# A change to a kernel

A Trainium2 kernel in raw Bass. Each change is traced through the code before it is run; then its result is given, and at the end why.

## The inputs

From the reference program:

~~~python
kernel_name = 'mk_seq_preln_d1_jaxref_r4_89ed1e'
_drawn_inputs = setup_inputs
def setup_inputs(seed: int=0):
    np.random.seed(seed)
    _w = jnp.asarray
    def _L0_attn_setup():
        import jax, jax.numpy as jnp
        import numpy as np
        ALPHA = 1.2
        A = 1.0
        BANDWIDTH = 1.0
        D_INTRINSIC = 2
        SPHERE_RADIUS = 1.0
        NUM_HEADS = 16
        HIDDEN = 256
        HEAD_DIM = HIDDEN // NUM_HEADS
        EPS = 1e-07
        def _l2norm(t):
            n = jnp.sqrt(jnp.sum(t * t, axis=-1, keepdims=True))
            return t / jnp.maximum(n, 1e-12)
        key = jax.random.key(seed)
        k1, k2, k3, k4, k5 = jax.random.split(key, 5)
        B, S = (2, 512)
        scale = 0.02
        return {'x': jax.random.normal(k1, (B, S, HIDDEN), dtype=jnp.float32), 'w_qkv': jax.random.normal(k2, (3 * HIDDEN, HIDDEN), dtype=jnp.float32) * scale, 'b_qkv': jnp.zeros((3 * HIDDEN,), dtype=jnp.float32), 'w_out': jax.random.normal(k3, (HIDDEN, HIDDEN), dtype=jnp.float32) * scale, 'b_out': jnp.zeros((HIDDEN,), dtype=jnp.float32)}
    _L0_attn_in = _L0_attn_setup()
    def _L0_ffn_setup():
        import jax, jax.numpy as jnp
        import numpy as np
        TOP_K = 2
        key = jax.random.key(seed)
        ks = jax.random.split(key, 8)
        B, S, D = (2, 512, 256)
        N_r, N_s = (16, 2)
        u = jax.random.normal(ks[0], (B, S, D), dtype=jnp.float32)
        centroids = jax.random.normal(ks[1], (N_r, D), dtype=jnp.float32)
        expert_biases = jnp.zeros((N_r,), dtype=jnp.float32)
        Wr = jax.random.normal(ks[2], (N_r, D, D), dtype=jnp.float32) * (1.0 / np.sqrt(D))
        br = jax.random.normal(ks[3], (N_r, D), dtype=jnp.float32) * 0.01
        Ws = jax.random.normal(ks[4], (N_s, D, D), dtype=jnp.float32) * (1.0 / np.sqrt(D))
        bs = jax.random.normal(ks[5], (N_s, D), dtype=jnp.float32) * 0.01
        return {'u': u, 'centroids': centroids, 'expert_biases': expert_biases, 'Wr': Wr, 'br': br, 'Ws': Ws, 'bs': bs}
    _L0_ffn_in = _L0_ffn_setup()
    _d = {'L0_attn_x': _L0_attn_in['x'], 'L0_attn_w_qkv': _L0_attn_in['w_qkv'], 'L0_attn_b_qkv': _L0_attn_in['b_qkv'], 'L0_attn_w_out': _L0_attn_in['w_out'], 'L0_attn_b_out': _L0_attn_in['b_out'], 'L0_ffn_centroids': _L0_ffn_in['centroids'], 'L0_ffn_expert_biases': _L0_ffn_in['expert_biases'], 'L0_ffn_Wr': _L0_ffn_in['Wr'], 'L0_ffn_br': _L0_ffn_in['br'], 'L0_ffn_Ws': _L0_ffn_in['Ws'], 'L0_ffn_bs': _L0_ffn_in['bs']}
    _x0 = _d['L0_attn_x']
    _d['L0_attn_x'] = jax.random.normal(jax.random.fold_in(jax.random.key(seed), 1), (2, 2048, 256), dtype=_x0.dtype)
    del _x0
    return _d
def setup_inputs(seed=0):
    import zlib
    import numpy as np
    out = dict(_drawn_inputs(seed))
    spreads = {'L0_attn_b_qkv': (0.0, 0.1),
     'L0_attn_b_out': (0.0, 0.1),
     'L0_ffn_expert_biases': (0.0, 0.8)}
    factors = {'L0_attn_w_qkv': 8.0, 'L0_ffn_br': 8.0, 'L0_ffn_bs': 8.0}
    for name, (base, spread) in spreads.items():
        noise = np.random.default_rng([zlib.crc32(name.encode()), seed]).standard_normal(out[name].shape)
        drawn = base * np.exp(spread * noise) if base else spread * noise
        out[name] = jnp.asarray(drawn.astype(out[name].dtype))
    for name, factor in factors.items():
        out[name] = (out[name] * factor).astype(out[name].dtype)
    return out
~~~

## The kernel

This version passes the check below. Parts that the changes do not touch are left out, as marked.

~~~python
import concourse.bass as bass
from concourse import mybir
from contextlib import ExitStack
def pre_ln_arccos_attention_moe_kernel(nc, x, w_qkv, b_qkv, w_out, b_out, centroids, expert_biases,
# ... lines 5 to 10 stand in the diff
    B, S, D = x.shape
    P = 128
    HD = 16
    H = D // HD
    NH = B * H
    KT = S // P
    BT = KT // 2
    NB = 2 * NH
    KC = D // P
    NR = Wr.shape[0]
    NS = Ws.shape[0]
    G = 4
    NG = B * S // (G * P)
    GPB = NG // B
# ... lines 25 to 27 left out
    POWER = -2.0 - 1.2
    LN_EPS = 1e-5
    TINY = 1e-12
    x_rows = x.rearrange("b s d -> (b s) d")
    out_rows = out.rearrange("b s d -> (b s) d")
# ... lines 33 to 38 stand in the diff
    expert_w = nc.dram_tensor("expert_w", (NC, P, KC, 2 * D), fp32, kind="Internal").ap()
    ctx = ExitStack()
    with ctx:
# ... lines 42 to 45 left out
        def sem(name):
            return ctx.enter_context(nc.semaphore(name))
        X = sb("X", [P, 2, BT, S], fp32)
        V = sb("V", [P, NH, KT, HD], fp32)
        stacks = sb("stacks", [P, 2, 2, S], bf16)
        vp = sb("vp", [P, BT, 32], fp32)
        ncol = sb("ncol", [P, BT], fp32)
# ... lines 53 to 59 stand in the diff
        order = sb("order", [P, NR], fp32)
        rows2 = sb("rows2", [P, 2, D], fp32)
# ... lines 62 to 64 left out
        small2 = sb("small2", [P, 256], fp32)
        ident = sb("ident", [P, P], fp32)
        identb = sb("identb", [P, P], bf16)
# ... lines 68 to 71 left out
        def carve(dims, dt=fp32, parts=P):
            n = 1
            for d in dims:
                n *= d
            words = n if dt == fp32 else n // 2
            v = flat[0:parts, at[0]:at[0] + words]
            at[0] += words
            assert at[0] <= 2 * BT * S
            if dt != fp32:
                v = v.bitcast(dt)
            if len(dims) == 1:
                return v
            names = "abcd"[:len(dims)]
            return v.rearrange("p (" + " ".join(names) + ") -> p " + " ".join(names),
                               **{m: d for m, d in zip(names, dims)})
# ... lines 87 to 93 stand in the diff
        xin = [carve([G, D]) for _ in range(2)]
        xn = [carve([G, D]) for _ in range(2)]
        xn_t = [carve([KC, GT]) for _ in range(2)]
        sq = [carve([2 * D]) for _ in range(2)]
# ... lines 98 to 119 left out
        b_in = sem("b_in")
        bias_ok = sem("bias_ok")
# ... lines 122 to 146 left out
        parts_out = [sem(f"parts_out{m}") for m in range(2)]
# ... lines 148 to 150 left out
        def wait(engine, semaphore, value):
            if not isinstance(value, int) or value > 0:
                engine.wait_ge(semaphore, value)
        held = sem("held")
# ... lines 155 to 162 stand in the diff
            bank = banks[i % 2]
            if i < 6:
                return w_t[:, :, i * P:(i + 1) * P], bank[:, 0:KC * P].rearrange("p (k n) -> p k n", k=KC)
            if i == 6:
                return wo_t[:, :, :], bank.rearrange("p (k n) -> p k n", k=KC)
            return cen_t[:, :, :], bank[:, 0:KC * NR].rearrange("p (k n) -> p k n", k=KC)
        def on(stage, k, j):
            if real(k, j):
                stage(k, j)
# ... lines 172 to 183 stand in the diff
                for _ in range(times):
                    sp.dma_start(stacks[row:row + HD, 0, buf, :],
# ... lines 186 to 195 stand in the diff
            for c in range(4):
                for p in range(3):
                    dst = qk_parts[c // 2, p, bass.ds((k // (GPB // 2)) * H + c % 2 * 8, 8), :,
                                   bass.ds((k % (GPB // 2)) * 2 * GT + m * GT, GT)]
                    sp.dma_start(dst, parts_t[m][:, p * 4 + c, :]).then_inc(parts_out[m], 16)
        with nc.Block() as block:
            @block.gpsimd
            def _(pool):
# ... lines 204 to 214 left out
                nc.gpsimd.memset(vp[:, :, :], 0.0).then_inc(made, 1)
                pool.wait_ge(made, 7)
                for m in (ident, identb):
                    nc.gpsimd.affine_select(out=m[:, :], in_=m[:, :], compare_op=ALU.not_equal, fill=1.0,
                                            base=0, pattern=[[-1, P]], channel_multiplier=1).then_inc(made, 1)
                nc.gpsimd.memset(vp[:, :, 17:18], 1.0).then_inc(made, 1)
# ... lines 221 to 226 stand in the diff
                    wait(pool, low_ok, t - 1)
                    nc.gpsimd.tensor_tensor(rest[j % 2], qn[j % 2], parts[j % 4][:, 0, :],
                                            ALU.subtract).then_inc(rest_ok, 1)
# ... lines 230 to 237 left out
                def slot(k, j):
                    if j % G == 0 and real(k, j + 2 * G):
                        next_rows(k, j // G + 2)
                    on(remainder, k, j - 1)
                    on(low, k, j - 2)
                slots(pool, slot)
            @block.sync
            def _(sp):
                for m in range(2):
# ... lines 247 to 253 stand in the diff
                    sp.dma_start(dst, src).then_inc(e_in, 16)
# ... lines 255 to 268 stand in the diff
                    act.wait_ge(w_ps, i + 1)
                    dst, src = weight_piece(i)
                    nc.scalar.activation(dst, src, ACT.Copy).then_inc(w_sb[0], 1)
# ... lines 272 to 305 left out
                def slot(k, j):
                    on(evacuate, k, j - 4)
                    on(squares, k, j)
                    on(norms, k, j)
                    on(high, k, j - 1)
                    on(middle, k, j - 2)
                    if j % G == G - 1 and real(k, j + G + 1):
                        deviations(k, j // G + 2)
                    if j % G == 2 and real(k, j + G - 2):
                        copies(k, j // G + 1)
# ... lines 316 to 320 left out
            def _(dve):
# ... lines 322 to 378 left out
                def slot(k, j):
                    on(biased, k, j)
                    on(evacuate, k, j - 4)
                    on(sums, k, j)
                    q = j % G
                    if q < 2 and real(k, j + G - q):
                        centre(k, j // G + 1, q * G // 2, (q + 1) * G // 2)
# ... lines 386 to 398 stand in the diff
                    nc.vector.tensor_copy(dst, src).then_inc(w_sb[1], 1)
# ... lines 400 to 405 left out
            def _(pe):
# ... lines 407 to 458 left out
                def slot(k, j):
                    on(parts_rows, k, j - 4)
                    on(project, k, j)
                    if j % G == 2 and real(k, j + G - 2):
                        rows_t(k, j // G + 1)
                rows_t(0, 0)
                slots(pe, slot)
                pe.wait_ge(b3_in, 48)
        nc.disable_value_cache = True
        ps_sum = banks[0]
# ... lines 469 to 474 stand in the diff
        first_act = sem("first_act")
# ... lines 476 to 479 left out
        sums_ok = sem("sums_ok")
        atan_ok = sem("atan_ok")
        log2_ok = sem("log2_ok")
        score_ok = sem("score_ok")
        nc_ok = sem("nc_ok")
        vp_ok = sem("vp_ok")
# ... lines 486 to 489 left out
        LAST = NB // 4 - 1
        SIDE = (LAST + 1) // 2
# ... lines 492 to 507 left out
        def small(*dims):
# ... lines 509 to 511 left out
            v = small2[:, cut[0]:cut[0] + n]
            cut[0] += n
            return v.rearrange("p (a d) -> p a d", a=2) if dims else v
        s_stat, s_mean = small(6), small(2)
# ... lines 516 to 521 stand in the diff
        en_in = sem("en_in")
        en_sum = sem("en_sum")
# ... lines 524 to 550 left out
        LOG_PIECES = ((0, 4), (4, 8))
        HALF_PIECES = ((0, 2), (2, 4), (4, 6), (6, 8))
# ... lines 553 to 558 stand in the diff
        scl = carve([256])
        raw = carve([KC, GT])
# ... lines 561 to 592 left out
        ps_y, ps_u, ps_l, ps_g = banks[3], banks[4], banks[5], banks[6]
        ps_l = ps_l[:, 0:NR]
# ... lines 595 to 621 left out
        def clips(n, i):
            if isinstance(n, int) and n == 1:
                return PER * ((BT if i < EARLY else 2 * BT) + i + 1)
            return n * 2 * BT * PER + PER * (i + 1)
        def mults(n, i):
            if isinstance(n, int) and n == 0:
# ... lines 628 to 640 stand in the diff
            for m in range(4):
                emit(SIDE, m, "tail")
            with engine.Fori(SIDE + 1, LAST) as k:
                for m in range(4):
                    emit(k, m, "tail")
            for m in range(4):
                emit(LAST, m, "tail")
        def expert(k, m):
# ... lines 649 to 654 stand in the diff
            return isinstance(k, int) and 4 * k + m == NB - 1
        with nc.Block() as block:
            @block.sync
            def _(sp):
# ... lines 659 to 703 left out
                def side_after(k, m):
                    side_chunks(k, m)
                    if m == 3:
# ... lines 707 to 712 stand in the diff
                        side_before(k, m)
                    if beside == "weights":
                        if isinstance(k, int) and k == 0:
                            for e, dst in enumerate((e_nat[:, :, :], e_other)):
                                sp.dma_start(dst, Ws[e].rearrange("(c p) d -> p c d", p=P)).then_inc(en_in, 16)
# ... lines 718 to 723 stand in the diff
                        for c in range(NC):
                            sp.dma_start(we_t[c], expert_w[c, :, :, 0:D if c == NC - 1 else 2 * D]).then_inc(t_in, 16)
                        for dst, row in sum_rows:
                            for own, q in sum_halves:
                                sp.dma_start(dst[own:own + 4 * (H - 1), :],
                                             head_out[H:NH - 1, :, row, q].rearrange("h j s -> (h j) s")).then_inc(t_sums, 16)
# ... lines 730 to 752 left out
                    if beside == "weights":
                        hold(sp, et_ok, expert(k, m) + 1)
                        if isinstance(k, int) and k == 0:
                            dst = expert_w[NC - 1, :, :, 0:D]
                        else:
# ... lines 758 to 768 stand in the diff
                def cosines(dst, m, i, q0, n):
                    buf = m // 2 % 2
                    keys = (m % 2 * BT + i) * P
# ... lines 772 to 806 left out
                def side_work(k, m):
                    t2 = k - SIDE
                    if m == 0:
                        pe.wait_ge(side_attn, t2 + 1)
                        for h in range(2):
                            dst = ps_misc[:, h * D:(h + 1) * D]
# ... lines 813 to 819 stand in the diff
                        for h in range(2):
                            for c in range(KC):
                                mm = nc.tensor.transpose(ps_misc[:, (h * KC + c) * P:(h * KC + c + 1) * P],
                                                         side_u[:, h, c * P:(c + 1) * P], ident[:, :])
                        mm.then_inc(side_u_ps, 1)
                        pe.wait_ge(side_ut, t2 + 1)
                        for h in range(2):
# ... lines 827 to 833 stand in the diff
                        for h in range(2):
                            mm = nc.tensor.transpose(ps_misc[0:NX, h * P:(h + 1) * P], gate2[:, h, :], ident[:, :])
# ... lines 836 to 841 stand in the diff
                    else:
                        pe.wait_ge(en_in, (expert(k, m) + 2) * 16)
                    for kc in range(KC):
                        for oc in range(KC):
                            mm = nc.tensor.transpose(ps_misc[:, (kc * KC + oc) * P:(kc * KC + oc + 1) * P],
                                                     e_nat[:, oc, kc * P:(kc + 1) * P], ident[:, :])
                    mm.then_inc(et_ps, 1)
                def emit(k, m, beside):
# ... lines 850 to 866 left out
                    if beside == "tail" and not starts(k, m) and not ends(k, m):
                        side_work(k, m)
# ... lines 869 to 874 stand in the diff
                        side_chunk(k, c, h)
                    if beside == "weights":
                        weights(k, m)
# ... lines 878 to 890 left out
            def _(dve):
# ... lines 892 to 899 left out
                def mult(k, m, i):
                    n = 4 * k + m
                    first = mults(n, i) - PER
                    for piece, (a, b) in enumerate(HALF_PIECES):
                        if i == a:
                            dve.wait_ge(half_ok, n * len(HALF_PIECES) + piece + 1)
                    for j in range(PER):
# ... lines 907 to 925 stand in the diff
                def link(ins):
                    steps[0] = steps[0] + 1
                    ins.then_inc(side_step, 1)
# ... lines 929 to 999 left out
                def side_work(k, m):
                    if m == 0:
                        side_residual(k)
                    if m == 1:
# ... lines 1004 to 1009 stand in the diff
                        dve.wait_ge(en_in, 32)
                        nc.vector.tensor_tensor(e_nat[:, :, :], e_nat[:, :, :], e_other, ALU.add).then_inc(en_sum, 1)
                    dve.wait_ge(et_ps, expert(k, m) + 1)
                    wait(dve, et_out, expert(k, m) * 16)
                    nc.vector.tensor_scalar(e_t, ps_misc.rearrange("p (k n) -> p k n", k=KC),
                                            1.0 / NS if shared else 1.0, None, ALU.mult).then_inc(et_ok, 1)
                def emit(k, m, beside):
                    todo = halves(m) if beside == "tail" else []
                    if ends(k, m):
                        for c, h in todo:
# ... lines 1020 to 1026 stand in the diff
                    if m % 2 == 1:
                        head = 2 * k + m // 2
                        dve.wait_ge(sum_ps, (head + 1) * KT)
                        wait(dve, head_stored, head * 16)
                        nc.vector.tensor_copy(evac[:, :], ps_sum).then_inc(sum_ok, 1)
                    if beside == "tail" and not starts(k, m):
                        if m == 0:
                            steps[0] = SCALE_STEPS + (k - SIDE) * PAIR_STEPS
                        side_work(k, m)
# ... lines 1036 to 1044 stand in the diff
                        side_gather(k, c, h)
                    if beside == "weights":
                        weights(k, m)
# ... lines 1048 to 1063 left out
            def _(pool):
                def square(k, m, i):
                    pool.wait_ge(cos_ok, clips(4 * k + m, i))
                    own = X[:, m % 2, i, :]
                    nc.gpsimd.tensor_tensor(own, own, own, ALU.mult).then_inc(square_ok, 1)
                def emit(k, m, beside):
# ... lines 1070 to 1075 stand in the diff
                    nc.gpsimd.tensor_tensor(own, own, own, ALU.mult).then_inc(first_pool, 1)
                for i in range(BT):
# ... lines 1078 to 1080 left out
            def _(act):
# ... lines 1082 to 1089 left out
                def halves(k, m):
# ... lines 1091 to 1095 left out
                    for a, b in HALF_PIECES:
                        own = tiles(m, a, b)
                        nc.scalar.activation(own, own, ACT.Sigmoid, scale=-0.5).then_inc(half_ok, 1)
                def angles(k, m):
                    n = 4 * k + m
                    for a, b in ATAN_PIECES:
# ... lines 1102 to 1108 stand in the diff
                    own = tiles(m, 0, BT)
                    nc.scalar.activation(own, own, ACT.Ln, bias=theta_c, scale=-2.0).then_inc(log2_ok, 1)
                    act.wait_ge(log2_ok, n + 1)
                    if ends(k, m):
                        act.wait_ge(vp_ok, n * len(EXP_PIECES))
                        for a, b in LAST_PIECES:
                            for i in range(a, b):
                                own = X[:, m % 2, i, :]
                                ins = nc.scalar.activation(own, own, ACT.Exp, scale=POWER, accum_out=ncol[:, i:i + 1])
# ... lines 1118 to 1127 stand in the diff
                        act.wait_ge(side_log, k - SIDE + 1)
                        nc.scalar.activation(s_inv, s_log, ACT.Exp, scale=-0.5).then_inc(side_inv, 1)
                    if beside == "tail" and m == 2:
                        act.wait_ge(side_l_ok, k - SIDE + 1)
                        nc.scalar.activation(s_exp, s_exp, ACT.Exp).then_inc(side_exp, 1)
                    if has(k, m + 1):
                        logs(k, m + 1)
                        halves(k, m + 1)
                        angles(k, m + 1)
                def first_square(i):
                    act.wait_ge(cos_ok, clips(0, i))
                    own = X[:, 0, i, :]
                    nc.scalar.activation(own, own, ACT.Square).then_inc(first_act, 1)
                def first_logs(i):
                    if i in POOL_FIRST:
                        act.wait_ge(first_pool, POOL_FIRST.index(i) + 1)
                    else:
# ... lines 1145 to 1150 stand in the diff
                first_square(2)
# ... lines 1152 to 1170 left out
        l_ps = sem("l_ps")
# ... lines 1172 to 1187 left out
        with nc.Block() as block:
# ... lines 1189 to 1246 left out
                def emit(k):
                    last = isinstance(k, int) and k == GPB - 1
                    if not last:
                        hold(sp, attn_ok, k * G + G)
                        load_sums(k + 1)
                        load_scales(k + 1)
                    for j in range(G):
                        if j == G - 2 and not last:
                            hold(sp, x1_ok, (k + 1) * G)
                            load_x(k + 1)
                        store(k, j)
                blocks(sp, emit)
            @block.tensor
            def _(pe):
# ... lines 1261 to 1277 left out
                def u_rows(k, j):
# ... lines 1279 to 1281 left out
                    for c in range(KC):
                        mm = nc.tensor.transpose(ps_u[:, c * P:(c + 1) * P], u[:, c * P:(c + 1) * P], ident[:, :])
                    mm.then_inc(u_ps, 1)
                def logits(k, j):
                    t = k * G + j
                    pe.wait_ge(ut_ok, t + 1)
# ... lines 1288 to 1294 stand in the diff
                    wait(pe, gt_ok, t)
                    nc.tensor.transpose(ps_gt[0:6 * NX, 0:P], gate_p[j % 2].rearrange("p a e -> p (a e)"),
                                        identb[:, :]).then_inc(g_ps, 1)
                def experts(k, j, c):
                    wait(pe, e_ok, (k * G + j) * STEPS + (-4, -2, -1, 2, 4, 6, 8, 10, 12)[c])
# ... lines 1300 to 1313 left out
                def emit(k):
                    for j in range(G):
                        nk, nj = (k, j + 1) if j < G - 1 else (k + 1, 0)
                        more = not final(k, j)
                        if more:
                            y(nk, nj)
                        for c in range(3):
                            experts(k, j, c)
                        if isinstance(k, int) and k == 0 and j == 0:
                            gates(0, 0)
                        if more:
                            u_rows(nk, nj)
                        for c in range(3, 5):
                            experts(k, j, c)
                        if more:
                            logits(nk, nj)
                        for c in range(5, 9):
                            experts(k, j, c)
                        if more:
                            gates(nk, nj)
# ... lines 1334 to 1356 left out
                def emit(k):
                    for j in range(G):
                        if not final(k, j):
                            tile(*((k, j + 1) if j < G - 1 else (k + 1, 0)))
# ... lines 1361 to 1462 left out
                def emit(k):
                    if not isinstance(k, int) or k:
                        count[0] = start + k * per[0]
                    for j in range(G):
                        nk, nj = (k, j + 1) if j < G - 1 else (k + 1, 0)
                        more = not final(k, j)
                        if more:
                            residual(nk, nj)
                        gather(k, j, 0)
                        gather(k, j, 1)
                        if more:
                            centred(nk, nj)
                        gather(k, j, 2)
                        gather(k, j, 3)
                        gather(k, j, 4)
                        if more:
                            highest(nk, nj)
                        gather(k, j, 5)
                        if more:
                            choose(nk, nj)
                        for c in range(6, 9):
                            gather(k, j, c)
                        if not (isinstance(k, int) and k == GPB - 1) and j < G - 1:
                            scaled(k + 1, j)
                            if j == G - 2:
                                scaled(k + 1, j + 1)
                    if isinstance(k, int) and k == 0:
                        per[0] = count[0] - start
# ... lines 1491 to 1511 left out
~~~

## The check

Each version is built for the chip and then run in the instruction-level simulator with its race detector on. The run must end, and the outputs must be finite and agree with the reference within bounds. A version can fail by a data race, a semaphore race, a deadlock, NaN or inf, wrong values, a read of memory that it has not written, or a refusal by the build. The simulator fills memory that was never written with NaN and refuses most reads of bytes that still belong to an earlier tile.

## Change 1, to the kernel above

~~~diff
--- before.py
+++ after.py
@@ -5,6 +5,7 @@
                                        Wr, br, Ws, bs, out):
     fp32 = mybir.dt.float32
     bf16 = mybir.dt.bfloat16
+    i32 = mybir.dt.int32
     ALU = mybir.AluOpType
     ACT = mybir.ActivationFunctionType
     AX = mybir.AxisListType
@@ -33,6 +34,7 @@
     qk_parts = nc.dram_tensor("qk_parts", (2, 3, NH, HD, S), bf16, kind="Internal").ap()
     head_out = nc.dram_tensor("head_out", (NH, 4, 32, 512), fp32, kind="Internal").ap()
     row_scale = nc.dram_tensor("row_scale", (NH, 4, 512), fp32, kind="Internal").ap()
+    v_park = nc.dram_tensor("v_park", (KT, P, D), fp32, kind="Internal").ap()
     NE = NR + 1
     NC = (NE + 1) // 2
     NX = NR + NS
@@ -53,7 +55,7 @@
         evac = sb("evac", [P, 512], fp32)
         wo_t = sb("wo_t", [P, KC, D], fp32)
         cen_t = sb("cen_t", [P, KC, NR], fp32)
-        NBIAS = D + NR
+        NBIAS = 4 * D + NR
         bias3 = sb("bias3", [3, NBIAS], bf16)
         ones3 = sb("ones3", [3, P], bf16)
         be_rows = sb("be_rows", [NX, D], fp32)
@@ -87,7 +89,8 @@
         psum = pb("psum", [P, 8, 512], fp32)
         banks = [psum[:, i, :] for i in range(8)]
         w_nat = carve([6, D])
-        w_t = carve([KC, 3 * D])
+        late = V[:, NH // 2:NH, :, :].rearrange("p a b c -> p (a b c)")
+        w_t = late[:, 0:KC * 3 * D].rearrange("p (k n) -> p k n", k=KC)
         bias_b = carve([3 * D])
         bias_row = carve([NBIAS], parts=1)
         bias_part = [carve([NBIAS], bf16, parts=1) for _ in range(3)]
@@ -155,8 +158,9 @@
         def hold(engine, semaphore, value):
             engine.wait_ge(semaphore, value)
             engine.sem_inc(held, 1)
-        TURNS = NG // 2
-        NT = NG * G
+        TURNS = GPB // 2
+        NT = GPB * G
+        assert TURNS == 2
         def real(k, j):
             return not isinstance(k, int) or 0 <= 2 * G * k + j < NT
         def weight_piece(i):
@@ -172,12 +176,9 @@
         def slots(engine, slot):
             for j in range(2 * G):
                 slot(0, j)
-            with engine.Fori(1, TURNS - 1) as k:
-                for j in range(2 * G):
-                    slot(k, j)
             for j in range(2 * G + 4):
                 slot(TURNS - 1, j)
-        def load_stacks(sp, k, h):
+        def load_queries(sp, k, h):
             head, buf = 2 * k + h, h % 2
             row = 0
             for part, times in ((0, 3), (1, 3), (2, 2)):
@@ -186,10 +187,15 @@
                                  qk_parts[0, part, bass.ds(head, 1), :, :].rearrange("o d s -> (o d) s")
                                  ).then_inc(stack_in, 16)
                     row += HD
+        def load_keys(sp, k, h):
+            head, buf = 2 * k + h, h % 2
             for row, n in ((0, 3), (3, 3), (6, 2)):
                 sp.dma_start(stacks[row * HD:(row + n) * HD, 1, buf, :],
                              qk_parts[1, 0:n, bass.ds(head, 1), :, :].rearrange("p o d s -> (p o) d s")
                              ).then_inc(stack_in, 16)
+        def load_stacks(sp, k, h):
+            load_queries(sp, k, h)
+            load_keys(sp, k, h)
         def store_parts(sp, k, m):
             hold(sp, pt0_ok, (2 * k + m) * G + G)
             hold(sp, pt1_ok, (2 * k + m) * G + G)
@@ -221,6 +227,13 @@
                 for e in range(NR):
                     nc.gpsimd.memset(order[:, e:e + 1], float(NR - e)).then_inc(made, 1)
                 nc.gpsimd.memset(gate2[:, :, NR:NX], 1.0 / NS).then_inc(made, 1)
+                pool.wait_ge(b_in, 48)
+                for i in range(3):
+                    nc.gpsimd.tensor_copy(bias_part[i], bias_row).then_inc(bias_ok, 1)
+                    pool.wait_ge(bias_ok, 2 * i + 1)
+                    if i < 2:
+                        nc.gpsimd.tensor_tensor(bias_row, bias_row, bias_part[i], ALU.subtract).then_inc(bias_ok, 1)
+                        pool.wait_ge(bias_ok, 2 * i + 2)
                 def remainder(k, j):
                     t = 2 * G * k + j
                     pool.wait_ge(hi_ok, t + 1)
@@ -247,7 +260,7 @@
                     sp.sem_inc(parts_out[m], 1)
                 sp.dma_start(w_nat, w_qkv.rearrange("(c p) d -> p c d", p=P)).then_inc(w_in, 16)
                 sp.dma_start(bias_b, b_qkv.rearrange("(a n) -> a n", a=1).broadcast_to([P, 3 * D])).then_inc(bb_in, 16)
-                for a, b, src in ((0, D, b_out), (D, NBIAS, expert_biases)):
+                for a, b, src in ((0, 3 * D, b_qkv), (3 * D, 4 * D, b_out), (4 * D, NBIAS, expert_biases)):
                     sp.dma_start(bias_row[:, a:b], src.rearrange("(a n) -> a n", a=1)).then_inc(b_in, 16)
                 for dst, src in ((wo_nat, w_out.rearrange("(c p) d -> p c d", p=P)), (cen_nat, centroids),
                                  (be_rows[0:NR, :], br), (be_rows[NR:NX, :], bs)):
@@ -255,14 +268,8 @@
                 sp.wait_ge(bias_ok, 5)
                 for i in range(3):
                     sp.dma_start(bias3[i:i + 1, :], bias_part[i]).then_inc(b3_in, 16)
-                half = TURNS // 2
-                for g in range(NG - 1):
+                for g in range(GPB - 1):
                     store_parts(sp, g // 2, g % 2)
-                    if g == 2 * half:
-                        for m in range(2):
-                            sp.wait_ge(parts_out[m], half * 192 + 1)
-                        for h in range(2):
-                            load_stacks(sp, 0, h)
             @block.scalar
             def _(act):
                 for i in range(0, 8, 2):
@@ -386,13 +393,6 @@
                     if q >= 2 and real(k, j + 2 * G - q):
                         statistics(k, j // G + 2, (q - 2) * G // 2, (q - 1) * G // 2)
                     on(unit, k, j)
-                dve.wait_ge(b_in, 32)
-                for i in range(3):
-                    nc.vector.tensor_copy(bias_part[i], bias_row).then_inc(bias_ok, 1)
-                    dve.wait_ge(bias_ok, 2 * i + 1)
-                    if i < 2:
-                        nc.vector.tensor_tensor(bias_row, bias_row, bias_part[i], ALU.subtract).then_inc(bias_ok, 1)
-                        dve.wait_ge(bias_ok, 2 * i + 2)
                 for i in range(1, 8, 2):
                     dve.wait_ge(w_ps, i + 1)
                     dst, src = weight_piece(i)
@@ -469,6 +469,33 @@
         CW = 1024
         PER = S // CW
         ps_cos = [psum[:, 1 + 2 * b:3 + 2 * b, :].rearrange("p a b -> p (a b)") for b in range(2)]
+        first = KC * 3 * D
+        tk_x = late[:, first:first + D]
+        tk_xt = late[:, first + D:first + 2 * D].rearrange("p (k n) -> p k n", k=KC)
+        tk_qk = late[:, first + 2 * D:first + 4 * D]
+        tk_rest = late[:, first + 4 * D:first + 6 * D]
+        tk_parts = late[:, first + 6 * D:first + 9 * D].bitcast(bf16).rearrange("p (a n) -> p a n", a=3)
+        tk_rows = late[:, first + 6 * D:first + 9 * D].bitcast(bf16).rearrange("p (a n) -> p a n", a=12)
+        tk_v = late[:, first + 9 * D:first + 10 * D]
+        assert first + 10 * D == NH // 2 * KT * HD
+        late_v = late.rearrange("p (t h d) -> p t h d", t=KT, h=H)
+        ps_tv = banks[5]
+        ps_tqk = banks[6]
+        tk_in = sem("tk_in")
+        tk_xn = sem("tk_xn")
+        tk_xt_ps = sem("tk_xt_ps")
+        tk_xt_ok = sem("tk_xt_ok")
+        tk_ps = sem("tk_ps")
+        tk_raw = sem("tk_raw")
+        tk_sq = sem("tk_sq")
+        tk_low = sem("tk_low")
+        tk_pt_ps = sem("tk_pt_ps")
+        tk_pt_ok = sem("tk_pt_ok")
+        tk_v_out = sem("tk_v_out")
+        tk_out = sem("tk_out")
+        tk_step = sem("tk_step")
+        v_in = sem("v_in")
+        TOKENS = KT
         cos_ps = sem("cos_ps")
         cos_ok = sem("cos_ok")
         square_ok = sem("square_ok")
@@ -516,6 +543,10 @@
         s_log, s_inv, s_tmp = small(), small(), small()
         s_top, s_sum, s_max = small(), small(), small()
         s_exp, s_eq, s_first, s_left = small(NR), small(NR), small(NR), small(NR)
+        NQ = 2 * H + 1
+        tk_stat, tk_mean = small2[:, 0:6], small2[:, 6:8]
+        tk_sum, tk_inv, tk_tmp = (small2[:, 8 + i * NQ:8 + (i + 1) * NQ] for i in range(3))
+        MAGIC = float(0x5f3759df)
         CHUNKS = {2: (0, 4), 3: (4, NC)}
         def halves(m):
             return [(c, h) for c in range(*CHUNKS.get(m, (0, 0))) for h in range(2)]
@@ -553,6 +584,8 @@
         ATAN_PIECES = ((0, 4), (4, 6), (6, 8))
         EXP_PIECES = ((0, 4), (4, 8))
         LAST_PIECES = ((0, 4), (4, 7), (7, 8))
+        def summed(m, beside, piece):
+            return beside == "tail" and m in (0, 3) and piece == 1
         at[0] = (KC * NC * 2 - KC) * D
         den = carve([256])
         nrow = carve([256])
@@ -628,13 +661,15 @@
                 return PER * (BT + EARLY + i + 1)
             return n * 2 * BT * PER + PER * (BT + i + 1)
         WEIGHTS = 1 + NR // 4
-        assert NS == 2 and NR % 4 == 0 and WEIGHTS < SIDE
+        assert NS == 2 and NR % 4 == 0 and WEIGHTS < SIDE and NR == TOKENS
         def periods(engine, emit):
             for m in range(4):
                 emit(0, m, "weights" if m == 3 else "")
-            with engine.Fori(1, WEIGHTS) as k:
+            with engine.Fori(1, WEIGHTS - 1) as k:
                 for m in range(4):
                     emit(k, m, "weights")
+            for m in range(4):
+                emit(WEIGHTS - 1, m, "weights")
             with engine.Fori(WEIGHTS, SIDE) as k:
                 for m in range(4):
                     emit(k, m, "")
@@ -649,6 +684,10 @@
             return 0 if isinstance(k, int) and k == 0 else 4 * (k - 1) + m + 1
         def has(k, m):
             return not (isinstance(k, int) and 4 * k + m >= NB)
+        def new_token(k, m):
+            return not (isinstance(k, int) and (expert(k, m) >= TOKENS or (k == 0 and m < 3)))
+        def old_token(k, m):
+            return not (isinstance(k, int) and k == 0)
         def starts(k, m):
             return isinstance(k, int) and k == SIDE and m == 0
         def ends(k, m):
@@ -707,6 +746,25 @@
                         for c in range(3):
                             side_chunk(k + 1, c)
                         side_store(k)
+                def load_token(t):
+                    sp.dma_start(tk_x, x_rows[bass.ds((KT + t) * P, P), :]).then_inc(tk_in, 16)
+                def token_after(k, m):
+                    t = expert(k, m)
+                    if old_token(k, m):
+                        hold(sp, tk_pt_ok, t * 2)
+                        for c in range(4):
+                            for p in range(3):
+                                sp.dma_start(qk_parts[c // 2, p, H + c % 2 * 8:H + c % 2 * 8 + 8, :, bass.ds((t - 1) * P, P)],
+                                             tk_rows[:, p * 4 + c, :]).then_inc(tk_out, 16)
+                    if new_token(k, m):
+                        hold(sp, tk_raw, t * 2 + 2)
+                        sp.dma_start(v_park[bass.ds(t, 1), :, :].rearrange("o p d -> (o p) d"), tk_v).then_inc(tk_v_out, 16)
+                        if not (isinstance(k, int) and t == TOKENS - 1):
+                            load_token(t + 1)
+                    else:
+                        sp.wait_ge(tk_out, TOKENS * 192)
+                        sp.wait_ge(tk_v_out, TOKENS * 16)
+                        sp.dma_start(late_v.rearrange("p t h d -> p t (h d)"), v_park.rearrange("t p d -> p t d")).then_inc(v_in, 16)
                 def emit(k, m, beside):
                     n = 4 * k + m
                     if beside == "tail":
@@ -718,6 +776,8 @@
                         else:
                             sp.dma_start(e_nat[:, :, :], Wr[bass.ds(4 * (k - 1) + m, 1), :, :].rearrange(
                                 "o (c p) d -> p (o c) d", p=P)).then_inc(en_in, 16)
+                    if beside == "weights" and not old_token(k, m) and new_token(k, m):
+                        load_token(0)
                     if ends(k, m):
                         sp.wait_ge(sum_ps, (NB - 1) * BT)
                         side_chunks(k, m)
@@ -758,11 +818,15 @@
                             dst = expert_w[bass.ds(2 * (k - 1) + m // 2, 1), :, :, m % 2 * D:(m % 2 + 1) * D].rearrange(
                                 "o p k n -> (o p) k n")
                         sp.dma_start(dst, e_t).then_inc(et_out, 16)
+                    if beside == "weights":
+                        token_after(k, m)
                     if beside == "tail" and not ends(k, m):
                         side_after(k, m)
                 store_parts(sp, TURNS - 1, 1)
                 for m in range(2):
                     sp.wait_ge(parts_out[m], TURNS * 192 + 1)
+                load_queries(sp, 0, 0)
+                load_stacks(sp, 0, 1)
                 periods(sp, emit)
             @block.tensor
             def _(pe):
@@ -813,7 +877,7 @@
                             for c in range(KC):
                                 nc.tensor.matmul(dst, side_raw[:, c, h * P:(h + 1) * P], wo_t[:, c, :],
                                                  start=(c == 0), stop=False)
-                            mm = nc.tensor.matmul(dst, ones3[:, :], bias3[:, 0:D], start=False, stop=True)
+                            mm = nc.tensor.matmul(dst, ones3[:, :], bias3[:, 3 * D:4 * D], start=False, stop=True)
                         mm.then_inc(side_y, 1)
                     if m == 1:
                         pe.wait_ge(side_u_ok, (t2 + 1) * 2)
@@ -827,7 +891,7 @@
                             dst = ps_misc[:, h * NR:(h + 1) * NR]
                             for c in range(KC):
                                 nc.tensor.matmul(dst, u2_t[:, h, c, :], cen_t[:, c, :], start=(c == 0), stop=False)
-                            mm = nc.tensor.matmul(dst, ones3[:, :], bias3[:, D:NBIAS], start=False, stop=True)
+                            mm = nc.tensor.matmul(dst, ones3[:, :], bias3[:, 4 * D:NBIAS], start=False, stop=True)
                         mm.then_inc(side_l_ps, 1)
                     if m == 2:
                         pe.wait_ge(side_gate, t2 + 1)
@@ -836,6 +900,32 @@
                         mm.then_inc(side_g_ps, 1)
                     if m == 3:
                         pe.wait_ge(side_gt, t2 + 1)
+                def token_rows(k, m):
+                    t = expert(k, m)
+                    if old_token(k, m):
+                        pe.wait_ge(tk_low, t)
+                        for half, dst in enumerate((ps_tqk.bitcast(bf16), ps_tv[:, D:2 * D].bitcast(bf16))):
+                            for b in range(8 * half, 8 + 4 * half):
+                                mm = nc.tensor.transpose(dst[:, (b - 8 * half) * P:(b - 8 * half + 1) * P],
+                                                         tk_parts[:, b // 4, b % 4 * P:(b % 4 + 1) * P], identb[:, :])
+                            mm.then_inc(tk_pt_ps, 1)
+                    if new_token(k, m):
+                        pe.wait_ge(tk_xn, t + 1)
+                        for c in range(KC):
+                            mm = nc.tensor.transpose(ps_tv[:, c * P:(c + 1) * P], tk_x[:, c * P:(c + 1) * P], ident[:, :])
+                        mm.then_inc(tk_xt_ps, 1)
+                def token_project(k, m):
+                    t = expert(k, m)
+                    if not new_token(k, m):
+                        return
+                    pe.wait_ge(tk_xt_ok, t + 1)
+                    if old_token(k, m):
+                        pe.wait_ge(tk_pt_ok, t * 2)
+                    for dst, a, b in ((ps_tqk, 0, 2 * D), (ps_tv[:, D:2 * D], 2 * D, 3 * D)):
+                        for c in range(KC):
+                            nc.tensor.matmul(dst, tk_xt[:, c, :], w_t[:, c, a:b], start=(c == 0), stop=False)
+                        mm = nc.tensor.matmul(dst, ones3[:, :], bias3[:, a:b], start=False, stop=True)
+                    mm.then_inc(tk_ps, 1)
                 def weights(k, m):
                     if isinstance(k, int) and k == 0:
                         pe.wait_ge(en_sum, 1)
@@ -869,6 +959,10 @@
                     for i in range(BT):
                         if i and has(k, m + 2):
                             clip(k, m + 2, i)
+                        if beside == "weights" and i == 1:
+                            token_rows(k, m)
+                        if beside == "weights" and i == 4:
+                            token_project(k, m)
                         for c, h in todo[i:i + 1]:
                             side_chunk(k, c, h)
                     for c, h in todo[BT:]:
@@ -907,19 +1001,26 @@
                         dve.wait_ge(cos_ps, first + j + 1)
                         part = X[:, m % 2, i, j * CW:(j + 1) * CW]
                         nc.vector.tensor_tensor(part, ps_cos[j % 2], part, ALU.mult).then_inc(cos_ok, 1)
-                def values(k, m, piece):
+                def values(k, m, piece, beside):
                     n = 4 * k + m
                     a, b = (LAST_PIECES if ends(k, m) else EXP_PIECES)[piece]
                     dve.wait_ge(score_ok, n * len(EXP_PIECES) + piece + 1)
-                    if not ends(k, m):
+                    if not ends(k, m) and summed(m, beside, piece):
+                        dve.sem_inc(sums_ok, 1)
+                    elif not ends(k, m):
                         nc.vector.reduce_sum(ncol[:, a:b], X[:, m % 2, a:b, :], AX.X).then_inc(sums_ok, 1)
                         dve.wait_ge(sums_ok, n * len(EXP_PIECES) + piece + 1)
                     wait(dve, sum_ps, (n - 1) * BT + b)
                     nc.vector.reciprocal(vp[:, a:b, HD:HD + 1].rearrange("p t o -> p (t o)"), ncol[:, a:b]).then_inc(nc_ok, 1)
                     dve.wait_ge(nc_ok, n * len(EXP_PIECES) + piece + 1)
-                    nc.vector.tensor_tensor(vp[:, a:b, 0:HD],
-                                            V[:, bass.ds(2 * k + m // 2, 1), m % 2 * BT + a:m % 2 * BT + b, :].rearrange(
-                                                "p o t d -> p (o t) d"),
+                    if beside == "tail":
+                        dve.wait_ge(v_in, 16)
+                        own_v = late_v[:, m % 2 * BT + a:m % 2 * BT + b, bass.ds(2 * (k - SIDE) + m // 2, 1), :].rearrange(
+                            "p t o d -> p t (o d)")
+                    else:
+                        own_v = V[:, bass.ds(2 * k + m // 2, 1), m % 2 * BT + a:m % 2 * BT + b, :].rearrange(
+                            "p o t d -> p (o t) d")
+                    nc.vector.tensor_tensor(vp[:, a:b, 0:HD], own_v,
                                             vp[:, a:b, HD:HD + 1].broadcast_to([P, b - a, HD]), ALU.mult).then_inc(vp_ok, 1)
                 SCALE_STEPS, PAIR_STEPS = 1, 24
                 steps = [0]
@@ -1004,6 +1105,69 @@
                         side_normal(k)
                     if m == 2:
                         side_choose(k)
+                TOKEN_STEPS, FEWER = 23, 5
+                taken = [0]
+                def tie(ins, apart=False):
+                    taken[0] = taken[0] + 1
+                    ins.then_inc(tk_step, 1)
+                    if apart:
+                        hold(dve, tk_step, taken[0])
+                    else:
+                        dve.wait_ge(tk_step, taken[0])
+                def token_norms(k, m):
+                    t = expert(k, m)
+                    before, now = old_token(k, m), new_token(k, m)
+                    taken[0] = t * TOKEN_STEPS - FEWER if before else 0
+                    if now:
+                        dve.wait_ge(tk_in, (t + 1) * 16)
+                        tie(nc.vector.bn_stats(tk_stat, tk_x), True)
+                        tie(nc.vector.bn_aggr(tk_mean, tk_stat))
+                        tie(nc.vector.tensor_scalar(tk_sum[:, 2 * H:NQ], tk_mean[:, 1:2], LN_EPS, None, ALU.add))
+                    if before:
+                        dve.wait_ge(tk_sq, t)
+                        tie(nc.vector.reduce_sum(tk_sum[:, 0:2 * H], tk_rest.rearrange("p (h d) -> p h d", d=HD), AX.X))
+                    a, b = 0 if before else 2 * H, NQ if now else 2 * H
+                    own, inv, tmp = tk_sum[:, a:b], tk_inv[:, a:b], tk_tmp[:, a:b]
+                    tie(nc.vector.tensor_scalar_max(own, own, TINY * TINY))
+                    tie(nc.vector.tensor_single_scalar(tmp.bitcast(i32), own.bitcast(i32), 1, ALU.logical_shift_right))
+                    tie(nc.vector.tensor_scalar(inv.bitcast(i32), tmp.bitcast(i32), -1.0, MAGIC, ALU.mult, ALU.add))
+                    for _ in range(3):
+                        tie(nc.vector.tensor_tensor(tmp, inv, inv, ALU.mult))
+                        tie(nc.vector.tensor_tensor(tmp, tmp, own, ALU.mult))
+                        tie(nc.vector.tensor_scalar(tmp, tmp, -0.5, 1.5, ALU.mult, ALU.add))
+                        tie(nc.vector.tensor_tensor(inv, inv, tmp, ALU.mult))
+                    if before:
+                        tie(nc.vector.tensor_tensor(tk_qk.rearrange("p (h d) -> p h d", d=HD),
+                                                    tk_qk.rearrange("p (h d) -> p h d", d=HD),
+                                                    tk_inv[:, 0:2 * H].unsqueeze(2).broadcast_to([P, 2 * H, HD]), ALU.mult))
+                        wait(dve, tk_out, (t - 1) * 192)
+                        tie(nc.vector.tensor_copy(tk_parts[:, 0, :], tk_qk))
+                        tie(nc.vector.tensor_tensor(tk_rest, tk_qk, tk_parts[:, 0, :], ALU.subtract))
+                        tie(nc.vector.tensor_copy(tk_parts[:, 1, :], tk_rest))
+                        nc.vector.tensor_tensor(tk_parts[:, 2, :], tk_rest, tk_parts[:, 1, :], ALU.subtract).then_inc(tk_low, 1)
+                    if now:
+                        nc.vector.tensor_scalar(tk_x, tk_x, tk_mean[:, 0:1], tk_inv[:, 2 * H:NQ], ALU.subtract,
+                                                ALU.mult).then_inc(tk_xn, 1)
+                def token_rows(k, m):
+                    t = expert(k, m)
+                    if old_token(k, m):
+                        dve.wait_ge(tk_pt_ps, t * 2)
+                        for half, src in enumerate((ps_tqk.bitcast(bf16), ps_tv[:, D:2 * D].bitcast(bf16))):
+                            n = 8 - 4 * half
+                            nc.vector.tensor_copy(tk_rows[:, 8 * half:8 * half + n, :],
+                                                  src.rearrange("p (c n) -> p c n", c=n)).then_inc(tk_pt_ok, 1)
+                    if new_token(k, m):
+                        dve.wait_ge(tk_xt_ps, t + 1)
+                        nc.vector.tensor_copy(tk_xt, ps_tv[:, 0:D].rearrange("p (k n) -> p k n", k=KC)).then_inc(tk_xt_ok, 1)
+                def token_raw(k, m):
+                    t = expert(k, m)
+                    if not new_token(k, m):
+                        return
+                    dve.wait_ge(tk_ps, t + 1)
+                    wait(dve, tk_low, t)
+                    nc.vector.tensor_copy(tk_qk, ps_tqk).then_inc(tk_raw, 1)
+                    wait(dve, tk_v_out, t * 16)
+                    nc.vector.tensor_copy(tk_v, ps_tv[:, D:2 * D]).then_inc(tk_raw, 1)
                 def weights(k, m):
                     shared = isinstance(k, int) and k == 0
                     if shared:
@@ -1020,7 +1184,7 @@
                             side_gather(k, c, h)
                         todo = []
                     for piece in range(len(LAST_PIECES if ends(k, m) else EXP_PIECES)):
-                        values(k, m, piece)
+                        values(k, m, piece, beside)
                     if has(k, m + 1):
                         for i in range(BT):
                             mult(k, m + 1, i)
@@ -1036,9 +1200,15 @@
                     if starts(k, m):
                         side_scales()
                         assert steps[0] == SCALE_STEPS
+                    if beside == "weights":
+                        token_norms(k, m)
                     for i in range(BT):
                         if has(k, m + 2):
                             clip(k, m + 2, i)
+                        if beside == "weights" and i == 2:
+                            token_rows(k, m)
+                        if beside == "weights" and i == 5:
+                            token_raw(k, m)
                         for c, h in todo[i:i + 1]:
                             side_gather(k, c, h)
                     for c, h in todo[BT:]:
@@ -1070,6 +1240,10 @@
                     if has(k, m + 2):
                         for i in range(BT):
                             square(k, m + 2, i)
+                    if beside == "weights" and new_token(k, m):
+                        t = expert(k, m)
+                        pool.wait_ge(tk_raw, t * 2 + 1)
+                        nc.gpsimd.tensor_tensor(tk_rest, tk_qk, tk_qk, ALU.mult).then_inc(tk_sq, 1)
                 for i in POOL_FIRST:
                     pool.wait_ge(cos_ok, clips(0, i))
                     own = X[:, 0, i, :]
@@ -1102,7 +1276,7 @@
                         act.wait_ge(cos_ok, mults(n, b - 1))
                         own = tiles(m, a, b)
                         nc.scalar.activation(own, own, ACT.Arctan).then_inc(atan_ok, 1)
-                def scores(k, m):
+                def scores(k, m, beside):
                     n = 4 * k + m
                     nc.scalar.preload_act_table_set("natural_log_exp_and_others")
                     act.wait_ge(atan_ok, (n + 1) * len(ATAN_PIECES))
@@ -1118,10 +1292,17 @@
                             ins.then_inc(score_ok, 1)
                         return
                     for piece, (a, b) in enumerate(EXP_PIECES):
+                        if summed(m, beside, piece):
+                            act.wait_ge(vp_ok, n * len(EXP_PIECES))
+                            for i in range(a, b):
+                                own = X[:, m % 2, i, :]
+                                ins = nc.scalar.activation(own, own, ACT.Exp, scale=POWER, accum_out=ncol[:, i:i + 1])
+                            ins.then_inc(score_ok, 1)
+                            continue
                         own = tiles(m, a, b)
                         nc.scalar.activation(own, own, ACT.Exp, scale=POWER).then_inc(score_ok, 1)
                 def emit(k, m, beside):
-                    scores(k, m)
+                    scores(k, m, beside)
                     if beside == "tail" and m == 1:
                         act.wait_ge(side_var, (k - SIDE + 1) * 2)
                         nc.scalar.activation(s_log, s_mean[:, :, 1], ACT.Ln, bias=eps_c).then_inc(side_log, 1)
@@ -1145,6 +1326,9 @@
                         act.wait_ge(first_act, i + 1 - len([j for j in POOL_FIRST if j < i]))
                     own = X[:, 0, i, :]
                     nc.scalar.activation(own, own, ACT.Ln, bias=one_c, scale=-1.0).then_inc(first_log, 1)
+                for m in range(2):
+                    act.wait_ge(parts_out[m], TURNS * 192 + 1)
+                load_keys(act, 0, 0)
                 nc.scalar.preload_act_table_set("natural_log_exp_and_others")
                 first_square(0)
                 first_logs(0)
@@ -1288,7 +1472,7 @@
                     wait(pe, exp_ok, t)
                     for c in range(KC):
                         nc.tensor.matmul(ps_l, u_t[j % 2][:, c, :], cen_t[:, c, :], start=(c == 0), stop=False)
-                    nc.tensor.matmul(ps_l, ones3[:, :], bias3[:, D:NBIAS], start=False, stop=True).then_inc(l_ps, 1)
+                    nc.tensor.matmul(ps_l, ones3[:, :], bias3[:, 4 * D:NBIAS], start=False, stop=True).then_inc(l_ps, 1)
                 def gates(k, j):
                     t = k * G + j
                     pe.wait_ge(part_ok, 4 * t + 4)
~~~

### Trace

1. Hunks in order.
   - `i32`; DRAM `v_park`; `NBIAS` 272 to 1040.
   - `w_t` moves into `late` (V, heads 16..31).
   - `TURNS`=2, `NT`=16; the Fori in `slots` goes.
   - `load_stacks` splits; the bias split moves from DVE to Pool, with `b_in` 48.
   - The phase-one stack load goes.
   - New `tk_*` views, banks 5 and 6, and semaphores.
   - `summed`; the last weights period is peeled off.
   - `token_after` on SP.
   - Bias slices become 3D:4D and 4D:NBIAS.
   - `token_rows` and `token_project` on PE; `values` reads `late_v`.
   - `token_norms`, `token_rows`, `token_raw` on DVE; a Pool square.
   - ACT `accum_out`; ACT issues `load_keys`.

2. Space in `late`: 16·16·16 = 4096 words. `w_t` takes 2·768 = 1536, then 10·256 = 2560, which is exactly 4096. `tk_parts` and `tk_rows` share 768 words, 1536 bf16 each. The carve grows by 768+1152−1536 = 384 words. `bias3` grows by 1536 bytes per partition. The full SBUF total cannot be formed from the printed lines.

3. Phase one. `slots` gives tiles 0..7, then 8..15, with four trailing trips for j-4. `real(1, j+8)` is false, so no fifth group is loaded. `store_parts` runs g=0,1,2 and the fourth store stays in block two. Each `parts_out[m]` reaches 2·192+1 = 385, which SP and ACT await. Can phase one write `late`? Batch 0 fills heads 0..15 only, so `w_t` survives.

4. Bias on Pool. Three DMAs make `b_in` 48. `bias_ok` runs 1,2,3,4,5, each awaited on Pool, and SP waits for 5. All operands are SBUF, so GpSimd may take them. The printed slices of `bias3` move together. The phase-three `y` body is left out, so any bias slice in it is not shown.

5. Stack loading. Queries of head 0 come from SP and its keys from ACT, eight and three DMAs on `stack_in`, 176 per head as before. Is the DRAM source landed? Both engines wait for 385 on each `parts_out`. The consuming wait is left out; the total is unchanged.

6. Token indices. (0,3) gives t=0; Fori k=1..3 gives t=1..12; k=4 gives 13..16. `new_token(4,3)` is false at 16, `old_token` is true. Fifteen later loads follow `load_token(0)`, hence 16. `tk_out` ends at 16·192 and `tk_v_out` at 256, both awaited before `late` is overwritten. PE's last `w_t` read precedes `tk_ps`, then `tk_raw`, `tk_sq`, `tk_low`, `tk_pt_ps`, `tk_pt_ok` 32, which SP holds on. That overwrite is closed.

7. DVE step count. t=0 has 3+3+12 = 18 ties. A middle trip has 3+1+3+12+4 = 23. The start `t*23-5` gives 18 at t=1 and 41 at t=2; t=16 starts at 363 = 18+15·23. The counts agree. The integer seed is computed in fp32 and rounded, and three Newton steps mend it. The clamp at 1e-24 keeps it finite.

8. Reuse of SBUF by tokens. `tk_x` is reloaded after `tk_raw` 2t+2, which follows the transposes. `tk_parts` is written after `tk_out` (t-1)·192, so token t-2's rows have been read. DVE writes `tk_rows` only after `tk_pt_ps` 2t, so PE has read `tk_parts`. Pool writes `tk_rest` after `tk_raw` 2t+1, and that copy follows `tk_low`. These close.

9. Deadlock. PE issues `token_rows` after clip 1 and needs only `token_norms`, which DVE runs before its loop. DVE reaches its `token_rows` after clip 2, which PE issues next. PE's `token_project` follows clip 4, and DVE has passed its `token_rows` by then. DVE's `token_raw` follows clip 5. `tk_v_out` t·16 comes from the previous SP period. No cycle appears.

10. Summed pieces. ACT waits `vp_ok` n·2 before writing `ncol[:, 4:8]`; DVE waits `score_ok`, and `dve.sem_inc(sums_ok,1)` keeps the count. The last period returns through its own path. This holds. `late_v` is (t h d), as loaded from `v_park`, and DVE waits `v_in` 16.

11. PSUM banks 5 and 6. Bank 6 holds q/k, then eight bf16 blocks. Bank 5 holds the x transpose in columns 0:256 and v, then four bf16 blocks, in 256:512. Is every PE write to bank 5 apart from DVE reads of it? `token_project` waits `tk_xt_ok` t+1 and `tk_pt_ok` 2t, so it is. The next period's transposes wait `tk_low`, behind `token_raw`, so they are.

12. Inside PE's `token_rows` at t=1: it waits `tk_low` 1, transposes into bank 6 then bank 5, raising `tk_pt_ps` to 2. It next does `pe.wait_ge(tk_xn, t + 1)` and transposes `tk_x` into `ps_tv[:, c * P:(c + 1) * P]`, bank 5. `tk_xn` 2 was raised in `token_norms`, before DVE began this period's copies, so it says nothing of them. DVE, after `tk_pt_ps` 2, copies bank 6 and then `ps_tv[:, D:2 * D]`, bank 5, and only afterwards waits `tk_xt_ps`. None of these waits orders that read against PE's write. The bytes differ, but the bank and all four quadrants coincide. The Trainium skill (PSUM) says a TensorE write and a VectorE read on one bank and quadrant collide even at disjoint columns, and that the guard must be by bank. DVE's long copy from bank 6 is timing, not order. It recurs for t=1..15.

13. Weighing. Values, counts and SBUF lifetimes trace clean where printed. The one access for which this trace found no order is the bank-5 pair in step 12, present in fifteen periods. If the detector judges PSUM only by bytes or by actual overlap in time, the version would run through. The expected failure is a bank conflict reported as a data race, ahead of any value fault.

Verdict before the run: it fails with a data race (chance of passing: 49 in 100).

### Result

The version passed the check.

## Why change 1 passed

A near version failed with a data race:

~~~text
RaceCondition: Single-core race (core 0)
READ(small2) without proper synchronization with prior op WRITE(small2) which is DVE instruction #421, but this READ is only synchronized with DVE instructions through #418.
Prior Instruction I-14515 : DVE BNStats wait:S[tk_in]>=R[DVE_tmp_14512] out=[dt.float32@small2_set:[[256, 128], [1, 6]]] in=[dt.float32@V_set+5632:[[8192, 128], [1, 256]]]  update:S[tk_step]++1
Current Instruction I-14528 : DVE BNStatsAggregate out=[dt.float32@small2_set+6:[[256, 128], [1, 2]]] in=[dt.float32@small2_set:[[256, 128], [1, 6]]]  update:S[tk_step]++1
~~~

From that version to this one:

~~~diff
--- before.py
+++ after.py
@@ -1106,5 +1106,5 @@
                     if m == 2:
                         side_choose(k)
-                TOKEN_STEPS = 19
+                TOKEN_STEPS, FEWER = 23, 5
                 taken = [0]
                 def tie(ins, apart=False):
@@ -1118,5 +1118,5 @@
                     t = expert(k, m)
                     before, now = old_token(k, m), new_token(k, m)
-                    taken[0] = t * TOKEN_STEPS
+                    taken[0] = t * TOKEN_STEPS - FEWER if before else 0
                     if now:
                         dve.wait_ge(tk_in, (t + 1) * 16)
@@ -1132,5 +1132,5 @@
                     tie(nc.vector.tensor_single_scalar(tmp.bitcast(i32), own.bitcast(i32), 1, ALU.logical_shift_right))
                     tie(nc.vector.tensor_scalar(inv.bitcast(i32), tmp.bitcast(i32), -1.0, MAGIC, ALU.mult, ALU.add))
-                    for _ in range(4):
+                    for _ in range(3):
                         tie(nc.vector.tensor_tensor(tmp, inv, inv, ALU.mult))
                         tie(nc.vector.tensor_tensor(tmp, tmp, own, ALU.mult))
~~~

The weakest place is the predicted `tk_step` count: `tie` waits on `taken[0]`, and each period resets it by formula. The deciding rule, from the code and the message, is that a wait which alone orders a read after a write must reach the true count at that write's increment. VectorE order alone does not make a read-after-write safe, as the Trainium skill (VectorE) states.

In the passing version t=0 makes 3+3+12 = 18 ties and each later trip through t=15 makes 3+1+3+12+4 = 23. `taken[0] = t * TOKEN_STEPS - FEWER if before else 0` gives 18 at t=1, 41 at t=2 and 363 at t=16, which is 18+15·23.

The near version ran four Newton rounds, so 22 ties and then 27, but started t=1 at 19. Its `bn_stats` raised the count to 23 while the wait asked for 20. Being 3 short, the wait can pass before `bn_stats` has finished, and that is what the message reports: `BNStatsAggregate` reads `small2` written by DVE instruction #421, but is ordered only through #418. The message numbers DVE instructions, not `tk_step` increments, and the clips, copies and multiplies that DVE issues between the 22nd tie and this `bn_stats` are numbered too, so its gap of 3 is not the count's shortfall. The shortfall would grow by 8 each token (not run).

The trace in hindsight. Step 12 decided the forecast. It took the transposes into `ps_tv[:, c * P:(c + 1) * P]` against the DVE copy of `ps_tv[:, D:2 * D]` as a pair the checker would report. The waits that step 12 names do not order that pair, and the columns are disjoint. What was assumed is that no other wait orders it. The step did not follow step 9, where DVE reaches its `token_rows` after clip 2, which PE issues after its own.

The pass does not settle the chip. The Trainium skill (PSUM) counts overlapping access to one bank and quadrant as a collision; the chip was not run.

Step 7 was right and closed the count that broke the near version. The other recounted figures hold.

To carry over. When a change resets a predicted semaphore count per trip by formula, count the increments of the first, middle and last trips after any change in an inner loop's trip count, and compare them with the constants.
